# A change to a kernel

A Trainium2 kernel in raw Bass. Each change is traced through the code before it is run; then its result is given, and at the end why.

## The inputs

The reference program's inputs, by name, type and shape:

~~~text
x: float32 [8, 256, 256]
ctx_1024: float32 [8, 120, 256]
L0_attn_Wq: float32 [256, 1024]
L0_attn_Wk: float32 [256, 1024]
L0_attn_Wv: float32 [256, 1024]
L0_attn_Wo: float32 [1024, 256]
L0_attn_bo: float32 [256]
L0_xattn_Wq: float32 [256, 256]
L0_xattn_Wk: float32 [256, 256]
L0_xattn_Wv: float32 [256, 256]
L0_xattn_gru_wih: float32 [768, 256]
L0_xattn_gru_whh: float32 [768, 256]
L0_xattn_gru_bih: float32 [768]
L0_xattn_gru_bhh: float32 [768]
L0_xattn_slot_norm_w: float32 [256]
L0_xattn_input_norm_w: float32 [256]
L0_ffn_gate_w: float32 [256, 8]
L0_ffn_gate_b: float32 [8]
L0_ffn_sh_w1: float32 [256, 1024]
L0_ffn_sh_b1: float32 [1024]
L0_ffn_sh_w2: float32 [1024, 256]
L0_ffn_sh_b2: float32 [256]
L0_ffn_ew1: float32 [8, 256, 1024]
L0_ffn_eb1: float32 [8, 1024]
L0_ffn_ew2: float32 [8, 1024, 256]
L0_ffn_eb2: float32 [8, 256]
~~~

## The kernel

This version passes the check below. Parts that the changes do not touch are left out, as marked.

~~~python
import itertools
from contextlib import ExitStack
import concourse.bass as bass
from concourse import mybir
F32 = mybir.dt.float32
F16 = mybir.dt.float16
BF16 = mybir.dt.bfloat16
U32 = mybir.dt.uint32
I32 = mybir.dt.int32
ALU = mybir.AluOpType
ACT = mybir.ActivationFunctionType
AX = mybir.AxisListType.X
P = 128
WS = 64.0
# ... lines 15 to 20 left out
HILO = ((0, 0), (0, 1), (1, 0))
# ... lines 22 to 24 left out
        mm = pe.matmul(out, w, x, start=first and n == 0, stop=last and n == len(products) - 1, **kw)
    return mm
def decoder_layer(nc, a, out):
    PE, SC, VE, PO, SY = nc.tensor, nc.scalar, nc.vector, nc.gpsimd, nc.sync
    NB, S, D = a["x"].shape
    M = a["ctx_1024"].shape[1]
    INNER = a["L0_attn_Wq"].shape[1]
    HD = 64
    E, _, I = a["L0_ffn_ew1"].shape
    T = NB * S
    NT, DC, IC = T // P, D // P, I // P
    PAIRS = INNER // P
    ITEMS = NB * PAIRS
    DOUBLES = PAIRS // 2
    STAGES = NB * DOUBLES
    G3 = 3 * D
    GT = 512
    NG = T // GT
    BG = GT // S
    ITERS = 3
    STEPS = ITERS * NG
    TG = GT // P
    NTILE = 2 * T // P + E - 1
    SCALE = float(HD) ** -0.5
    XSCALE = float(D) ** -0.5
    top = ExitStack()
    with top:
        def sb(ctx, name, shape, dt=F32):
            return ctx.enter_context(nc.sbuf_tensor(name, shape, dt))
        def sem(name):
            return top.enter_context(nc.semaphore(name))
        STAGED = 3
        ps = top.enter_context(nc.psum_tensor("ps", [P, 8, 512], F32))
        ident = sb(top, "ident", [P, P])
        ones = sb(top, "ones", [P, P])
        one_f16 = sb(top, "one_f16", [P, 1], F16)
        one_h = one_f16[:, 0:1]
# ... lines 62 to 64 left out
        xs = sb(top, "xs", [P, NT, D])
        dst = sb(top, "dst", [P, NTILE], I32)
        xT = sb(top, "xT", [P, NG, 2, DC, GT], F16)
        slots = sb(top, "slots", [P, NG, DC, GT])
        sw = sb(top, "sw", [P, 8 * I], F16)
        xg = sb(top, "xg", [P, 2, D + 2])
# ... lines 71 to 75 left out
        b2s = sb(top, "b2s", [P, D])
# ... lines 77 to 86 left out
        def part(t, at, n, dt=F32):
            v = t if t.dtype == dt else t.bitcast(dt)
            size = 2 if dt == F16 else 4
            return v[:, at // size:at // size + n]
# ... lines 91 to 93 left out
        rows_x = nc.dram_tensor("rows_x", [P + T, D + 2], F32, kind="Internal").ap()
        back_y = nc.dram_tensor("back_y", [P + T, D], F32, kind="Internal").ap()
        SHARED_PIECES = 4
        PIECES = SHARED_PIECES + 4 * E
        halves = nc.dram_tensor("halves", [PIECES, P, 2 * I], F16, kind="Internal").ap()
        const_fill, const_cut, const_ve = sem("const_fill"), sem("const_cut"), sem("const_ve")
        zeroed = sem("zeroed")
        def constants_pool():
            PO.memset(ident[:, :], 0.0).then_inc(const_fill, 1)
            PO.wait_ge(const_fill, 1)
            PO.affine_select(out=ident[:, :], in_=ident[:, :], compare_op=ALU.not_equal, fill=1.0, base=0,
                             pattern=[[-1, P]], channel_multiplier=1).then_inc(const_cut, 1)
            PO.memset(mask[:, :], 0.0).then_inc(const_fill, 1)
            PO.memset(one_h, 1.0)
            PO.memset(ones[:, :], 1.0).then_inc(const_fill, 1)
            PO.memset(powh[:, :], -0.5).then_inc(const_fill, 1)
            PO.wait_ge(const_fill, 4)
# ... lines 111 to 117 stand in the diff
            VE.wait_ge(const_fill, 6)
            VE.tensor_copy(iota_r[:, :], iotai[:, :]).then_inc(const_ve, 1)
# ... lines 120 to 122 left out
        wn = [part(sw_flat, 6 * I * i, 6 * D).rearrange("p (g n) -> p g n", n=D) for i in range(2)]
        wk, wq = (part(sw_flat, 12 * I + 2 * I * i, DC * D).rearrange("p (c n) -> p c n", c=DC) for i in range(2))
        wv = part(slots_flat, 4 * NB * D, DC * D).rearrange("p (c n) -> p c n", c=DC)
        ctxt = part(slots_flat, 0, NB * D).rearrange("p (b n) -> p b n", b=NB)
# ... lines 127 to 150 left out
        wst = [sb(held, f"wst{i}", [P, DC * INNER]) for i in range(4)]
# ... lines 152 to 213 left out
        def prep_vector(n):
            bank = ps[:, 6, :]
            VE.wait_ge(xw_mm, n + 1)
            if n < TURNS:
# ... lines 218 to 225 left out
                else:
                    VE.tensor_scalar(cols(whh[0]), src, WS, None, ALU.mult).then_inc(xw_hi, 1)
                    VE.wait_ge(xw_hi, s + 1)
                    VE.scalar_tensor_tensor(cols(whh[1]), src, WS, cols(whh[0]), ALU.mult,
                                            ALU.subtract).then_inc(xw_out, 1)
# ... lines 231 to 234 left out
            elif n < FOLDS:
# ... lines 236 to 239 left out
                else:
                    VE.tensor_copy(wb[:, r, D:G3], bank).then_inc(xw_out, 1)
            else:
# ... lines 243 to 246 left out
                VE.scalar_tensor_tensor(kq[1][:, d, m], bank[:, 0:half], snw[:, d:d + 1], kq[0][:, d, m], ALU.mult,
                                        ALU.subtract).then_inc(xw_out, 1)
        def context_biases():
# ... lines 250 to 254 left out
            VE.tensor_scalar(snw[:, :], nw[:, 1, :], XSCALE * WS, None, ALU.mult).then_inc(bias_done, 1)
            VE.wait_ge(bias_done, 4)
        def context_squares(b):
            if b == 0:
                SC.wait_ge(xw_in, 16 * NLOAD)
                SC.wait_ge(w_lo, 10)
# ... lines 261 to 280 left out
        def folded_low(q):
            src, parts, r, cols, scale = FOLDED[q]
            VE.wait_ge(c_made, 1 + q + 1)
            VE.scalar_tensor_tensor(parts[1][:, r, cols], src[:, r, cols], scale, parts[0][:, r, cols], ALU.mult,
                                    ALU.subtract).then_inc(xw_out, 1)
        def vw_bank(i):
            return (6, 0, 2, 3, 1, 2, 3, 1, 0)[i] if i <= 2 * 4 else i % 4
        def vw_tensor(i):
# ... lines 289 to 293 left out
                PE.wait_ge(h_out, SHARES_MADE - KEYS)
                PE.wait_ge(xw_out, KEYS + len(FOLDED))
# ... lines 296 to 302 stand in the diff
            rows, cols = slice(b * M, (b + 1) * M), slice(k * 3 * P, (k + 1) * 3 * P)
            mm = split_matmuls(PE, ps[0:M, vw_bank(i), 0:3 * P], [
                ([pnh[h][:, r, rows] for h in range(2)], [wbh[h][:, r, cols] for h in range(2)]) for r in range(DC)])
# ... lines 306 to 308 left out
        def vw_high(i):
            SC.wait_ge(vw_mm, i + 1)
            SC.copy(vw_part(i, 0), ps[0:M, vw_bank(i), 0:3 * P]).then_inc(vw_hi, 1)
        def vw_low(i):
            VE.wait_ge(vw_hi, i + 1)
            VE.tensor_tensor(vw_part(i, 1), ps[0:M, vw_bank(i), 0:3 * P], vw_part(i, 0), ALU.subtract).then_inc(vw_lo, 1)
# ... lines 315 to 332 left out
        def high_part(n):
# ... lines 334 to 339 left out
            SC.copy(sh[n % NG][0][:, :, :], slots[:, n % NG, :, :]).then_inc(h_hi, 1)
# ... lines 341 to 373 left out
        def low_part(n):
# ... lines 375 to 377 left out
            VE.tensor_tensor(sh[n % NG][1][:, :, :], slots[:, n % NG, :, :], sh[n % NG][0][:, :, :],
                             ALU.subtract).then_inc(h_lo, 1)
# ... lines 380 to 385 left out
        def slot_root(n):
            PO.wait_ge(r_msq, meaned(n))
            if n >= 1:
# ... lines 389 to 402 stand in the diff
            mv = sb(c, "mv", [P, 2, 2])
            ve = sb(c, "ve", [P, 2])
            rstd = sb(c, "rstd", [P, 2])
            warm = sb(c, "warm", [P, 1])
            piece = [sb(c, f"piece{u}", [P, I]) for u in range(STAGED)]
            parted = [sb(c, f"parted{u}", [P, 2 * I], F16) for u in range(STAGED)]
# ... lines 409 to 416 stand in the diff
                sem(k) for k in ("qk_mm", "v_mm", "s_mm", "p_turned", "o_mm", "y_mm"))
# ... lines 418 to 426 stand in the diff
            FIRST_COLS = INNER // 2
# ... lines 428 to 434 left out
            def query_tile(t):
                return slice(0, P) if t == 0 else slice(P, 3 * P)
# ... lines 437 to 446 left out
            LOW_SHARES = 4
            PIECES_EARLY = 3
# ... lines 449 to 451 left out
            low_shares, high_at, made = {}, {}, 0
# ... lines 453 to 460 left out
            assert made == LOW_SHARES * PIECES
# ... lines 462 to 467 left out
            def piece_place(q):
                src = piece_source(q)
                return piece[q % STAGED][:, :].rearrange("p (k n) -> p k n", k=src.shape[1])
            def piece_part(q, i):
                k = IC // 2 if q >= SHARED_PIECES and q % 4 >= DC else 1
                return parted[q % STAGED][:, :].rearrange("p (k i n) -> p k i n", k=k, i=2)[:, :, i, :]
            def like_part(q):
                k = IC // 2 if q >= SHARED_PIECES and q % 4 >= DC else 1
                return piece[q % STAGED][:, :].rearrange("p (k n) -> p k n", k=k)
            def piece_high(q):
                SC.wait_ge(p_in[q % STAGED], 16 * (q // STAGED + 1))
                if q >= STAGED:
                    SC.wait_ge(p_out[q % STAGED], 16 * (q // STAGED))
                SC.mul(piece_part(q, 0), like_part(q), WS).then_inc(p_hi, 1)
            def piece_low(n):
                q, at = n // LOW_SHARES, n % LOW_SHARES
                if at == 0:
                    VE.wait_ge(p_hi, q + 1)
                def share(v):
                    if v.shape[1] == LOW_SHARES:
                        return v[:, at, :]
                    return v[:, 0, at * I // LOW_SHARES:(at + 1) * I // LOW_SHARES]
                VE.scalar_tensor_tensor(share(piece_part(q, 1)), share(like_part(q)), WS, share(piece_part(q, 0)), ALU.mult,
                                        ALU.subtract).then_inc(p_lo, 1)
            def piece_load(q):
                if q >= STAGED:
                    SY.wait_ge(p_lo, LOW_SHARES * (q - STAGED + 1))
                SY.dma_start(piece_place(q), piece_source(q)).then_inc(p_in[q % STAGED], 16)
# ... lines 496 to 501 stand in the diff
                into = [w[:, :].rearrange("p (c n) -> p c n", c=DC) for w in wst]
                SY.dma_start(xs[:, 0:2, :], xv[:, 0:2, :]).then_inc(x_in[0], 16)
                SY.dma_start(into[WQ][:, :, 0:FIRST_COLS], wv["q"][:, :, 0:FIRST_COLS]).then_inc(w_in[WQ], 16)
                SY.dma_start(into[WV][:, :, 0:FIRST_COLS], wv["v"][:, :, 0:FIRST_COLS]).then_inc(w_in[WV], 16)
                for n, k in ((WQ, "q"), (WK, "k"), (WV, "v")):
                    SY.dma_start(into[n][:, :, FIRST_COLS:INNER], wv[k][:, :, FIRST_COLS:INNER]).then_inc(w_rest, 16)
                SY.dma_start(wst[WO][:, :].rearrange("p (s n) -> p s n", s=PAIRS),
                             a["L0_attn_Wo"].rearrange("(s p) n -> p s n", p=P)).then_inc(w_in[WO], 16)
                bo_row = a["L0_attn_bo"].rearrange("(o d) -> o d", o=1)
                SY.dma_start(bo[:, :], bo_row.broadcast_to((P, D))).then_inc(bo_in, 16)
                SY.dma_start(xs[:, 4:NT, :], xv[:, 4:NT, :]).then_inc(x_in[2], 16)
                for q in range(PIECES_EARLY):
# ... lines 514 to 526 stand in the diff
                xv = a["x"].rearrange("b (t p) d -> p (b t) d", p=P)
                wv = {k: a[f"L0_attn_W{k}"].rearrange("(c p) n -> p c n", p=P) for k in "qkv"}
                into = [w[:, :].rearrange("p (c n) -> p c n", c=DC) for w in wst]
                SC.dma_start(into[WK][:, :, 0:FIRST_COLS], wv["k"][:, :, 0:FIRST_COLS]).then_inc(w_in[WK], 16)
                SC.dma_start(xs[:, 2:4, :], xv[:, 2:4, :]).then_inc(x_in[1], 16)
                SC.wait_ge(const_fill, 4)
                SC.activation(warm[:, :], powh[:, 0:1], ACT.Exp)
            def attention_pool():
                def normalise(m, p):
                    u = m % 2
                    PO.wait_ge(recip, 2 * m + p + 1)
                    for h in (2 * p, 2 * p + 1):
# ... lines 539 to 545 stand in the diff
                    rows = xs[:, 2 * b:2 * b + 2, :]
                    PO.tensor_tensor(rows, rows, bo[:, :].unsqueeze(1).broadcast_to((P, 2, D)),
# ... lines 548 to 551 left out
                for j in range(FIRST, LAST + 1):
                    if j >= 0 and j % DOUBLES == 0 and j // DOUBLES < NB:
                        add_bias(j // DOUBLES)
# ... lines 555 to 560 stand in the diff
                        context_root()
                    for q in FOLDED_AT.get(j, ()):
# ... lines 563 to 566 left out
                PO.wait_ge(zeroed, 32)
            def attention_tensor():
                def turn_inputs(b):
                    PE.wait_ge(x_in[min(b, 2)], 16)
# ... lines 571 to 574 left out
                    for ch in range(DC):
                        for t in range(S // P):
                            tr = PE.transpose(ps[:, bank, ch * S + t * P:ch * S + t * P + P],
# ... lines 578 to 592 stand in the diff
                        PE.wait_ge(qk_out, n)
                    if n % PAIRS == 0:
                        PE.wait_ge(x_hi, b + 1)
                        PE.wait_ge(x_lo, b + 1)
                    for k in range(2):
                        if n == 0:
                            PE.wait_ge(w_lo, k + 1)
                        if n == PAIRS // 2:
                            PE.wait_ge(w_lo, k + 4)
                        w = [[wqkv[h][:, ch, k, cols] for h in range(2)] for ch in range(DC)]
                        x = [[batch_xT(h, b)[:, ch, :] for h in range(2)] for ch in range(DC)]
# ... lines 604 to 613 stand in the diff
                                mm = PE.matmul(ps[:, 2 + 2 * p + h, query_tile(t)], qk[p][r, 0, t * P:t * P + P],
# ... lines 615 to 629 stand in the diff
                    if m == 0:
                        PE.wait_ge(w_lo, 3)
                    if m >= 2:
                        PE.wait_ge(o_hi, m - 1)
# ... lines 634 to 639 stand in the diff
                        x = [[batch_xT(h, b)[:, ch, t * P:t * P + P] for h in range(2)] for ch in range(DC)]
                        w = [[wqkv[h][:, ch, 2, at:at + 2 * P] for h in range(2)] for ch in range(DC)]
                        mm = split_matmuls(PE, ps[:, 1, t * 2 * P:(t + 1) * 2 * P], list(zip(x, w)))
                    mm.then_inc(v_mm, 1)
                def output_projection(m):
                    b, slot = m // DOUBLES, 2 * (m % DOUBLES)
                    PE.wait_ge(o_lo, m + 1)
                    PE.wait_ge(o_hi, m + 1)
                    if b == 0:
                        PE.wait_ge(w_lo, 7 + slot // 2)
# ... lines 650 to 696 left out
            def attention_scalar():
# ... lines 698 to 702 left out
                def weight_high(i):
                    n, h = CUTS[i]
                    if n == WO or h == 0:
                        SC.wait_ge(w_in[n], 16)
                    else:
                        SC.wait_ge(w_rest, 48)
                    hi = wqkv[0][:, :, n, :] if n < 3 else wo[0][:, :, :]
                    src = wst[n][:, :].rearrange("p (c n) -> p c n", c=DC if n < 3 else PAIRS)
                    SC.mul(weight_part(hi, n, h), weight_part(src, n, h), WS).then_inc(w_hi, 1)
                def exponentials(m, p):
                    u = m % 2
                    for h in (2 * p, 2 * p + 1):
                        SC.wait_ge(masked, 8 * m + 2 * (h + 1))
                        for t in range(2):
                            at = prob[u][:, h, query_tile(t)]
                            SC.activation(at, at, ACT.Exp, bias=nmx[u][:, h, t:t + 1], scale=-1.0,
                                          accum_out=den[u][:, h, t:t + 1]).then_inc(exped, 1)
                def queries_keys(n):
                    SC.wait_ge(qk_mm, n + 1)
                    if n >= 2:
# ... lines 723 to 744 stand in the diff
                inputs_high(1)
                weight_high(2)
                for j in range(FIRST, LAST + 1):
                    if 0 <= j < STAGES:
                        values_out(j)
                    if 0 <= j + 1 < STAGES:
# ... lines 751 to 760 left out
                    if 0 < j < STAGES - 2:
                        queries_keys(2 * (j + 2))
                    if 0 <= j < STAGES:
                        probs_turned(j)
                    for q in high_at.get(j, ()):
# ... lines 766 to 768 left out
                        context_squares(2 * (j - SHARES) + 1)
                    if share_at(j) is not None and share_at(j) >= KEYS:
# ... lines 771 to 776 stand in the diff
                        high_part(0)
                    if batch_turned(j) is not None:
# ... lines 779 to 785 left out
            def attention_vector():
                def inputs_low(b):
                    VE.wait_ge(x_hi, b + 1)
                    bank = input_bank(b)
                    VE.tensor_tensor(batch_xT(1, b),
                                     ps[:, bank, :].rearrange("p (c t) -> p c t", c=DC),
                                     batch_xT(0, b), ALU.subtract).then_inc(x_lo, 1)
                def weight_low(i):
                    n, h = CUTS[i]
                    VE.wait_ge(w_hi, i + 1)
                    hi, lo = ((w[:, :, n, :] for w in wqkv) if n < 3 else (w[:, :, :] for w in wo))
                    src = wst[n][:, :].rearrange("p (c n) -> p c n", c=DC if n < 3 else PAIRS)
                    VE.scalar_tensor_tensor(weight_part(lo, n, h), weight_part(src, n, h), WS, weight_part(hi, n, h),
                                            ALU.mult, ALU.subtract).then_inc(w_lo, 1)
                def masks(m, p):
# ... lines 801 to 807 stand in the diff
                            VE.tensor_tensor_reduce(prob[u][:, h, r], ps[:, 2 + h, r], mask[:, r], -SCALE, HIGHEST,
                                                    ALU.add, ALU.min, nmx[u][:, h, t:t + 1]).then_inc(masked, 1)
                def reciprocals(m, p):
# ... lines 811 to 826 stand in the diff
                    VE.wait_ge(y_mm, SHARES * (b + 1))
                    VE.scalar_tensor_tensor(rows, ps[:, 7, :].rearrange("p (t n) -> p t n", n=D), 1 / WS, rows, ALU.mult,
                                            ALU.add).then_inc(y_added, 1)
                    VE.wait_ge(y_added, b + 1)
                    for t in range(2):
                        VE.bn_stats(bst[:, t, :], xs[:, 2 * b + t, :]).then_inc(y_stat, 1)
# ... lines 833 to 840 left out
                def first_norm(b):
                    VE.wait_ge(y_rstd, b + 1)
                    for t in range(2):
                        row = xs[:, 2 * b + t, :]
                        VE.tensor_scalar(row, row, mv[:, t, 0:1], rstd[:, t:t + 1], ALU.subtract,
# ... lines 846 to 848 left out
                weight_low(1)
                inputs_low(1)
# ... lines 851 to 856 stand in the diff
                    if j == LAST:
                        vw_low(0)
                        vw_low(1)
                    for n in low_shares.get((j, 0), ()):
                        piece_low(n)
                    if 0 <= j + 1 < STAGES:
# ... lines 863 to 870 stand in the diff
                        first_norm(batch_ending(j - 1))
                    share = share_at(j)
                    if share is not None and share < KEYS:
                        prep_vector(share)
                    for q in FOLDED_AT.get(j - 1, ()):
                        folded_low(q)
                    for i in LOW_AT.get(j, ()):
                        weight_low(i)
                    for n in low_shares.get((j, 1), ()):
# ... lines 880 to 916 left out
        tri, earlier, lg = (mask[:, k * P:(k + 1) * P] for k in range(3))
# ... lines 918 to 921 left out
        def norm_back(g):
# ... lines 923 to 925 left out
            for t in range(TG):
                for ch in range(DC):
                    at = (t % 2) * D + ch * P
# ... lines 929 to 931 left out
        def norm_sum(g):
            rows = xs[:, g * TG:(g + 1) * TG, :]
            VE.wait_ge(n_back, g + 1)
            VE.tensor_tensor(rows, ps[:, norm_pair(g):norm_pair(g) + 2, :].rearrange("p b (t d) -> p (b t) d", d=D),
                             rows, ALU.add).then_inc(n_sum, 1)
# ... lines 937 to 1437 left out
        with ExitStack() as c:
# ... lines 1439 to 1457 left out
            def route(*shape):
# ... lines 1459 to 1461 left out
                at = [next(route_at) for _ in range(n)][0]
# ... lines 1463 to 1471 left out
            slot, top_w = route(2, NT), route(NT, 2)
# ... lines 1473 to 1475 left out
            behind, places, turn_at = route(1), route(P), route(NT)
# ... lines 1477 to 1497 left out
            rows_out = [sem(f"rows_out{u}") for u in range(2)]
# ... lines 1499 to 1505 stand in the diff
            MF = MS - IC
# ... lines 1507 to 1510 left out
            def gather(i):
                PO.indirect_dma_start(xg[:, i % 2, :], None, rows_x,
                                      bass.IndirectOffsetOnAxis(ap=dst[:, i:i + 1], axis=0)).then_inc(rows_in[i % 2], 16)
            def store_tokens(g):
                SY.wait_ge(n_norm, TG * (g + 1))
                SY.dma_start(rows_x[P + g * GT:P + (g + 1) * GT, 0:D].rearrange("(t p) d -> p t d", p=P),
                             xs[:, g * TG:(g + 1) * TG, :]).then_inc(x_stored, 16)
            BASES = (0, 1, NG - 1, 2)
            def store_base(g):
                SY.wait_ge(O_sum, BASES.index(g) + 1)
                SY.dma_start(back_y[P + g * GT:P + (g + 1) * GT, :].rearrange("(t p) d -> p t d", p=P),
                             xs[:, g * TG:(g + 1) * TG, :] if g == NG - 1 else shared[g]).then_inc(
# ... lines 1523 to 1528 left out
            def ffn_sync():
                SY.wait_ge(s_out, 2 * STEPS)
                for e in range(E):
                    for k in range(2):
# ... lines 1533 to 1536 left out
                        for p in (q, q + 1):
                            SY.wait_ge(p_out[p % STAGED], 16 * (p // STAGED + 1))
                        home = e1[:, e, :, :, :].rearrange("p c i n -> p c (i n)") if k == 0 else e2[
                            :, e, :, :, :].rearrange("p (h b) i n -> p h (b i n)", h=2)
                        SY.dma_start(home, halves[q:q + 2].rearrange("q p n -> p q n")).then_inc(e_in, 16)
# ... lines 1542 to 1552 left out
            def number_constants():
# ... lines 1554 to 1556 left out
                PO.iota(turns, pattern=[[P, NT]], base=0, channel_multiplier=0).then_inc(made, 1)
                PO.iota(pos, pattern=[[1, P]], base=0, channel_multiplier=0).then_inc(made, 1)
                PO.iota(tok, pattern=[[P, NT]], base=1, channel_multiplier=1).then_inc(made, 1)
# ... lines 1560 to 1565 left out
            def ffn_pool():
                def hidden_low(m):
# ... lines 1568 to 1570 left out
                    PO.tensor_tensor(hh[m % 3][1], hf[m % 2], hh[m % 3][0], ALU.subtract).then_inc(H_low, 1)
# ... lines 1572 to 1586 left out
            def experts_from(engine, i):
                _, values = nc.values_load_multi_w_load_instructions(
# ... lines 1589 to 1846 left out
            def shared_base(g):
                rows = xs[:, g * TG:(g + 1) * TG, :]
# ... lines 1849 to 1896 left out
            def experts_pool():
# ... lines 1898 to 1907 left out
                PO.tensor_scalar(ident_up, ident[:, :], WS, None, ALU.mult).then_inc(made, 1)
# ... lines 1909 to 1915 left out
            CT = 2
            CHUNKS = NT // CT
            EARLY = NT - TG
# ... lines 1919 to 1922 left out
            def experts_tensor():
# ... lines 1924 to 1930 left out
                def down_chunk(i, e, k):
# ... lines 1932 to 1934 left out
                    yield PE.matmul(ps[:, 4 + u, 0:D], he[u][1][:, k, :], w[:, 0:D], start=False, stop=k == IC - 1,
                                    skip_group_check=True)
# ... lines 1937 to 1965 left out
                def add_sums():
# ... lines 1967 to 1973 stand in the diff
                    for n in range(2):
# ... lines 1975 to 2002 left out
            def experts_scalar():
                def turned(i):
# ... lines 2005 to 2007 left out
                    SC.copy(xgT[i % 2][0], ps[:, 7, 0:D].rearrange("p (c t) -> p c t", c=DC)).then_inc(g_hi, 1)
                def front(i):
# ... lines 2010 to 2018 left out
                    SC.copy(he[i % 2][0], zf.rearrange("p (k t) -> p k t", k=IC)).then_inc(U_hi, 1)
# ... lines 2020 to 2040 left out
            def experts_vector():
                def turned(i):
# ... lines 2043 to 2045 left out
                    VE.tensor_tensor(xgT[i % 2][1], ps[:, 7, 0:D].rearrange("p (c t) -> p c t", c=DC), xgT[i % 2][0],
                                     ALU.subtract).then_inc(g_lo, 1)
                    u, col = i % 2, slice(i, i + 1)
                    VE.tensor_tensor(picked[:, col], xg[:, u, D:D + 1], choice[0][:, col], ALU.mult).then_inc(picks, 1)
# ... lines 2050 to 2062 left out
                def hidden_low(i):
                    VE.wait_ge(U_hi, i + 1)
                    VE.tensor_tensor(he[i % 2][1], zf.rearrange("p (k t) -> p k t", k=IC), he[i % 2][0],
                                     ALU.subtract).then_inc(U_lo, 1)
# ... lines 2067 to 2101 left out
                        late_low(MF + i - (NTILE - 2))
            def late_low(m):
# ... lines 2104 to 2112 stand in the diff
                for q in (0, 1, *range(EARLY // CT, CHUNKS), *range(2, EARLY // CT)):
                    combine_load(SY, q)
                ov = out.rearrange("b (t p) d -> p (b t) d", p=P)
                for q in range(CHUNKS):
                    if q < EARLY // CT:
                        SY.wait_ge(f_norm, CT * (q + 1))
                    else:
                        SY.wait_ge(f_late, CT * (q + 1) - EARLY)
                    SY.dma_start(ov[:, q * CT:(q + 1) * CT, :], xs[:, q * CT:(q + 1) * CT, :]).then_inc(stored, 16)
                SY.wait_ge(stored, 16 * CHUNKS)
            def sums(t):
                late = t - EARLY
                return xs[:, t, :] if late < 0 else ps[:, down_bank(NG - 1) + late // 2, late % 2 * D:late % 2 * D + D]
            FOURS = EARLY // TG
            FOUR_ROOTED = 4
            def combine_vector():
# ... lines 2129 to 2135 stand in the diff
                        VE.bn_aggr(mv3[:, t, :], st3[:, t, :]).then_inc(f_stat, 1)
                for m in range(MF + 2, MS - 1):
# ... lines 2138 to 2142 left out
                for n in range(TG // CT):
                    first = EARLY + CT * n
# ... lines 2145 to 2147 left out
                    VE.wait_ge(f_stat, done + 2 * CT)
# ... lines 2149 to 2155 left out
            def combine_pool():
# ... lines 2157 to 2165 left out
                for n in range(TG // CT):
                    u = slice(EARLY + CT * n, EARLY + CT * n + CT)
                    PO.wait_ge(f_stat, 2 * EARLY + (2 * CT + 1) * (n + 1))
                    PO.tensor_tensor(rs3[:, u], ve3[:, u], powh[:, 0:CT], ALU.pow).then_inc(f_rstd, 1)
# ... lines 2170 to 2204 left out
~~~

## The check

Each version is built for the chip and then run in the instruction-level simulator with its race detector on. The run must end, and the outputs must be finite and agree with the reference within bounds. A version can fail by a data race, a semaphore race, a deadlock, NaN or inf, wrong values, a read of memory that it has not written, or a refusal by the build. The simulator fills memory that was never written with NaN and refuses most reads of bytes that still belong to an earlier tile.

## Change 1, to the kernel above

~~~diff
--- before.py
+++ after.py
@@ -111,7 +111,7 @@
             for at in (0, 2 * P):
                 PO.affine_select(out=mask[:, at:at + P], in_=mask[:, at:at + P], compare_op=ALU.is_ge, fill=-1e9 / SCALE, base=0,
                                  pattern=[[-1, P]], channel_multiplier=1).then_inc(const_cut, 1)
-            PO.memset(zrow[:, :], 0.0).then_inc(const_fill, 1)
+            PO.memset(zrow, 0.0).then_inc(const_fill, 1)
             PO.iota(iotai[:, :], pattern=[[-1, E]], base=E, channel_multiplier=0).then_inc(const_fill, 1)
             PO.iota(ramp_i[:, :], pattern=[[1, NTILE]], base=0, channel_multiplier=0).then_inc(const_fill, 1)
         def constants_vector():
@@ -296,7 +296,7 @@
             elif i == 1:
                 PE.wait_ge(qk_out, ITEMS)
             elif i < 4:
-                PE.wait_ge(pT_out, 2 * STAGES)
+                PE.wait_ge(masked, 8 * STAGES)
             else:
                 PE.wait_ge(o_hi, STAGES)
                 PE.wait_ge(o_lo, STAGES)
@@ -389,14 +389,19 @@
                 PO.wait_ge(rb_mm, n)
             PO.tensor_tensor(rms[:, :], msq[:, :], powh[:, 0:TG], ALU.pow).then_inc(r_pow, 1)
         p_out = [sem(f"p_out{u}") for u in range(STAGED)]
+        loaded = [sem(f"loaded{q}") for q in range(NT // 2)]
+        w_in, x_in = loaded[0:4], loaded[4:7]
         with ExitStack() as c:
             wo = [sb(c, f"wo{i}", [P, PAIRS, D], F16) for i in range(2)]
-            bo = sb(c, "bo", [P, D])
-            zrow = sb(c, "zrow", [P, D + 2])
+            bo = b2s
+            zrow = xg[:, 0, :]
             qk = [part(slots_flat, 4 * 3 * DC * GT + 8 * S * i, 2 * S).rearrange("p (k t) -> p k t", k=2) for i in range(2)]
-            v_sb = [sb(c, f"v{i}", [P, S // P, 2, P]) for i in range(2)]
+            v_sb = [v.rearrange("p (k n) -> p k n", n=P) for v in (xg[:, 1, 0:S], part(wst[0], 4 * DC * G3, S))]
+            v_parts = [[sb(c, f"v{i}_{h}", [P, S // P, P], F16) for h in range(2)] for i in range(2)]
             prob = [sb(c, f"prob{i}", [P, 4, 384]) for i in range(2)]
-            pT = sb(c, "pT", [P, 4, 384])
+            pT = sb(c, "pT", [P, 2, 384])
+            p_parts = sb(c, "p_parts", [P, 2, 2, 384], F16)
+            pT_parts = [sb(c, f"pT_parts{u}", [P, 2, 2, 3, P], F16) for u in range(2)]
             oT = [sb(c, f"oT{i}", [P, PAIRS, S], F16) for i in range(2)]
             nmx, den, rden = ([sb(c, f"{k}{u}", [P, 4, 2]) for u in range(2)] for k in ("nmx", "den", "rden"))
             bst = sb(c, "bst", [P, 2, 6])
@@ -409,8 +414,6 @@
             bo_in = sem("bo_in")
             p_in = [sem(f"p_in{u}") for u in range(STAGED)]
             p_hi, p_lo = sem("p_hi"), sem("p_lo")
-            w_in = [sem(f"w_in{i}") for i in range(4)]
-            x_in = [sem(f"x_in{i}") for i in range(3)]
             w_rest, w_hi, w_lo, bo_added = sem("w_rest"), sem("w_hi"), sem("w_lo"), sem("bo_added")
             x_turned, x_hi, x_lo = sem("x_turned"), sem("x_hi"), sem("x_lo")
             qk_mm, v_mm, s_mm, p_turned, o_mm, y_mm = (
@@ -418,9 +421,13 @@
             qk_out, v_out, masked, exped = (sem(k) for k in ("qk_out", "v_out", "masked", "exped"))
             recip, normed, pT_out, o_hi, o_lo = (
                 sem(k) for k in ("recip", "normed", "pT_out", "o_hi", "o_lo"))
+            v_hi, v_lo, prob_hi, prob_lo = (sem(k) for k in ("v_hi", "v_lo", "prob_hi", "prob_lo"))
+            parts_turned = [sem(f"parts_turned{u}") for u in range(2)]
             y_added, y_stat, y_rstd, y_out = (sem(k) for k in ("y_added", "y_stat", "y_rstd", "y_out"))
             nc.all_engine_barrier()
             FIRST, LAST = -2, STAGES
+            P_UP, V_UP = 4096.0, 8.0
+            O_UP = P_UP * V_UP
             X_EARLY = 2
             SHARES = PAIRS // 2
             WQ, WK, WV, WO = range(4)
@@ -496,6 +503,15 @@
             def piece_store(q):
                 SY.wait_ge(p_lo, LOW_SHARES * (q + 1))
                 SY.dma_start(halves[q], parted[q % STAGED][:, :]).then_inc(p_out[q % STAGED], 16)
+            def turned_parts(engine, m):
+                engine.wait_ge(parts_turned[m % 2], 16 * (m // 2 + 1))
+            def turn_parts(m):
+                SY.wait_ge(prob_lo, m + 1)
+                if m >= 2:
+                    SY.wait_ge(o_mm, m - 1)
+                SY.dma_start_transpose(
+                    out=pT_parts[m % 2][:, :, :, :, :].rearrange("p i h k q -> p (i h k) q"),
+                    in_=p_parts[:, :, :, :].rearrange("p i h n -> p (i h n)")).then_inc(parts_turned[m % 2], 16)
             def attention_sync():
                 xv = a["x"].rearrange("b (t p) d -> p (b t) d", p=P)
                 wv = {k: a[f"L0_attn_W{k}"].rearrange("(c p) n -> p c n", p=P) for k in "qkv"}
@@ -514,13 +530,17 @@
                     piece_load(q)
                 context_loads()
                 SY.wait_ge(const_fill, 5)
-                SY.dma_start(rows_x[0:P, :], zrow[:, :]).then_inc(zeroed, 16)
+                SY.dma_start(rows_x[0:P, :], zrow).then_inc(zeroed, 16)
                 SY.dma_start(back_y[0:P, :], zrow[:, 0:D]).then_inc(zeroed, 16)
-                for q in range(PIECES + STAGED - 1):
-                    if PIECES_EARLY <= q < PIECES:
-                        piece_load(q)
-                    if q >= STAGED - 1:
-                        piece_store(q - STAGED + 1)
+                for j in range(-1, STAGES):
+                    for place in range(3):
+                        if place == 1 and j + 1 < STAGES:
+                            turn_parts(j + 1)
+                        for n in low_shares.get((j, place), ()):
+                            if n % LOW_SHARES == LOW_SHARES - 1:
+                                if n // LOW_SHARES + STAGED < PIECES:
+                                    piece_load(n // LOW_SHARES + STAGED)
+                                piece_store(n // LOW_SHARES)
                 for q in range(PIECES - STAGED, PIECES):
                     SY.wait_ge(p_out[q % STAGED], 16 * (q // STAGED + 1))
             def attention_loads():
@@ -539,7 +559,11 @@
                         for t in range(2):
                             r = query_tile(t)
                             PO.tensor_scalar(prob[u][:, h, r], prob[u][:, h, r], rden[u][:, h, t:t + 1],
-                                             1.0, ALU.mult, ALU.mult).then_inc(normed, 1)
+                                             P_UP if p == 0 else O_UP, ALU.mult, ALU.mult).then_inc(normed, 1)
+                def probs_low(m):
+                    PO.wait_ge(prob_hi, m + 1)
+                    PO.tensor_tensor(p_parts[:, 1, :, :], prob[m % 2][:, 0:2, :], p_parts[:, 0, :, :],
+                                     ALU.subtract).then_inc(prob_lo, 1)
                 def add_bias(b):
                     PO.wait_ge(x_turned, b + 1)
                     PO.wait_ge(bo_in, 16)
@@ -555,6 +579,7 @@
                     if 0 <= j + 1 < STAGES:
                         normalise(j + 1, 0)
                         normalise(j + 1, 1)
+                        probs_low(j + 1)
                     if batch_ending(j) is not None and j < LAST:
                         root(batch_ending(j))
                     if j == 8:
@@ -578,15 +603,14 @@
                                               xs[:, 2 * b + t, ch * P:ch * P + P], ident[:, :])
                     tr.then_inc(x_turned, 1)
                 def turn_prob(m):
-                    for p in range(2):
-                        if m + 1 < STAGES:
-                            PE.wait_ge(masked, 8 * (m + 1) + 4 * (p + 1))
-                        PE.wait_ge(normed, 8 * m + 4 * (p + 1))
-                        for h in (2 * p, 2 * p + 1):
-                            for blk in range(3):
-                                mm = PE.transpose(ps[:, 2 + h, blk * P:blk * P + P],
-                                                  prob[m % 2][:, h, blk * P:blk * P + P], ident[:, :])
-                        mm.then_inc(p_turned, 1)
+                    if m + 1 < STAGES:
+                        PE.wait_ge(masked, 8 * (m + 2))
+                    PE.wait_ge(normed, 8 * (m + 1))
+                    for h in (2, 3):
+                        for blk in range(3):
+                            mm = PE.transpose(ps[:, 2 + h, blk * P:blk * P + P],
+                                              prob[m % 2][:, h, blk * P:blk * P + P], ident[:, :])
+                    mm.then_inc(p_turned, 1)
                 def project_qk(n):
                     b, cols = n // PAIRS, slice(n % PAIRS * P, n % PAIRS * P + P)
                     if n >= 1:
@@ -604,10 +628,12 @@
                         mm = split_matmuls(PE, ps[:, 0, k * S:(k + 1) * S], list(zip(w, x)))
                     mm.then_inc(qk_mm, 1)
                 def scores(m):
-                    if m >= 2:
-                        PE.wait_ge(pT_out, 2 * (m - 1))
+                    if m >= 1:
+                        PE.wait_ge(masked, 8 * m)
                     for p in range(2):
                         PE.wait_ge(qk_out, 2 * m + p + 1)
+                        if p == 1 and m >= 2:
+                            PE.wait_ge(pT_out, m - 1)
                         for t in range(2):
                             for h in range(2):
                                 r = slice(HD * h, HD * h + HD)
@@ -615,15 +641,23 @@
                                                qk[p][r, 1, 0:(t + 1) * P], start=True, stop=True)
                         mm.then_inc(s_mm, 1)
                 def weigh_values(m):
-                    PE.wait_ge(pT_out, 2 * (m + 1))
                     PE.wait_ge(v_out, min(m + 2, STAGES))
-                    for p in range(2):
-                        for t, key, at in ((0, 0, 0), (1, 0, P), (1, 1, 2 * P)):
+                    PE.wait_ge(v_lo, min(m + 2, STAGES))
+                    turned_parts(PE, m)
+                    for blk, (t, key) in enumerate(((0, 0), (1, 0), (1, 1))):
+                        for n, (i, j) in enumerate(HILO):
                             for h in range(2):
                                 r = slice(HD * h, HD * h + HD)
-                                mm = PE.matmul(ps[r, 1, (2 * p + t) * P:(2 * p + t) * P + P], v_sb[m % 2][:, key, p, r],
-                                               pT[:, 2 * p + h, at:at + P], start=key == 0, stop=key == t,
-                                               skip_group_check=True)
+                                PE.matmul(ps[r, 1, t * P:t * P + P], v_parts[m % 2][i][:, key, r],
+                                          pT_parts[m % 2][:, j, h, blk, :], start=key == 0 and n == 0,
+                                          stop=key == t and n == len(HILO) - 1, skip_group_check=True)
+                    PE.wait_ge(pT_out, m + 1)
+                    for t, key, at in ((0, 0, 0), (1, 0, P), (1, 1, 2 * P)):
+                        for h in range(2):
+                            r = slice(HD * h, HD * h + HD)
+                            mm = PE.matmul(ps[r, 1, (2 + t) * P:(2 + t) * P + P], v_sb[m % 2][:, key, r],
+                                           pT[:, h, at:at + P], start=key == 0, stop=key == t,
+                                           skip_group_check=True)
                     mm.then_inc(o_mm, 1)
                 def project_v(m):
                     b, at = m // DOUBLES, m % DOUBLES * 2 * P
@@ -634,6 +668,7 @@
                         PE.wait_ge(o_lo, m - 1)
                     elif m == 1:
                         PE.wait_ge(v_out, 1)
+                        PE.wait_ge(v_lo, 1)
                     if m == DOUBLES // 2:
                         PE.wait_ge(w_lo, 6)
                     for t in range(S // P):
@@ -723,22 +758,31 @@
                         SC.wait_ge(s_mm, n - 1)
                     SC.mul(qk[n % 2][:, :, :], ps[:, 0, :].rearrange("p (k t) -> p k t", k=2), 1 / WS).then_inc(qk_out, 1)
                 def probs_turned(m):
-                    SC.wait_ge(p_turned, 2 * m + 2)
+                    SC.wait_ge(p_turned, m + 1)
                     if m >= 1:
                         SC.wait_ge(o_mm, m)
-                    SC.copy(pT[:, 2:4, :], ps[:, 4:6, 0:384]).then_inc(pT_out, 1)
+                    SC.copy(pT[:, :, :], ps[:, 4:6, 0:384]).then_inc(pT_out, 1)
+                def probs_high(m):
+                    SC.wait_ge(normed, 8 * m + 4)
+                    if m >= 1:
+                        turned_parts(SC, m - 1)
+                    SC.copy(p_parts[:, 0, :, :], prob[m % 2][:, 0:2, :]).then_inc(prob_hi, 1)
                 def values_out(m):
                     SC.wait_ge(v_mm, m + 1)
                     if m >= 2:
                         SC.wait_ge(o_mm, m - 1)
-                    SC.mul(v_sb[m % 2][:, :, :, :], ps[:, 1, :].rearrange("p (t m n) -> p t m n", t=2, m=2),
-                           1 / WS).then_inc(v_out, 1)
+                    v = ps[:, 1, :].rearrange("p (t m n) -> p m t n", t=2, m=2)
+                    if m == 1:
+                        SC.wait_ge(w_lo, 4)
+                    SC.mul(v_sb[m % 2], v[:, 1, :, :], 1 / WS).then_inc(v_out, 1)
+                    SC.mul(v_parts[m % 2][0][:, :, :], v[:, 0, :, :], V_UP / WS).then_inc(v_hi, 1)
                 def heads_high(m):
                     slot, b = 2 * (m % DOUBLES), m // DOUBLES
                     SC.wait_ge(o_mm, m + 1)
                     if b >= 1:
                         SC.wait_ge(y_mm, (b - 1) * SHARES + slot // 2 + 1)
-                    SC.copy(oT[0][:, slot:slot + 2, :].rearrange("p s q -> p (s q)"), ps[:, 1, :]).then_inc(o_hi, 1)
+                    SC.mul(oT[0][:, slot:slot + 2, :].rearrange("p s q -> p (s q)"), ps[:, 1, :],
+                           1 / O_UP).then_inc(o_hi, 1)
                 inputs_high(0)
                 weight_high(0)
                 weight_high(1)
@@ -771,6 +815,8 @@
                         prep_scalar(share_at(j), 6)
                     for i in HIGH_AT.get(j, ()):
                         weight_high(i)
+                    if 0 <= j + 1 < STAGES:
+                        probs_high(j + 1)
                     if j + 2 < STAGES:
                         queries_keys(2 * (j + 2) + 1)
                     if j == LAST - 1:
@@ -801,7 +847,8 @@
                     u = m % 2
                     VE.wait_ge(s_mm, 2 * m + p + 1)
                     if p == 0 and m >= 2:
-                        VE.wait_ge(p_turned, 2 * (m - 1))
+                        VE.wait_ge(p_turned, m - 1)
+                        VE.wait_ge(prob_lo, m - 1)
                     for h in (2 * p, 2 * p + 1):
                         for t in range(2):
                             r = query_tile(t)
@@ -811,16 +858,18 @@
                     u, h = m % 2, slice(2 * p, 2 * p + 2)
                     VE.wait_ge(exped, 8 * m + 4 * (p + 1))
                     VE.reciprocal(rden[u][:, h, :], den[u][:, h, :]).then_inc(recip, 1)
-                def probs_turned(m):
-                    VE.wait_ge(p_turned, 2 * m + 1)
-                    if m >= 1:
-                        VE.wait_ge(o_mm, m)
-                    VE.tensor_copy(pT[:, 0:2, :], ps[:, 2:4, 0:384]).then_inc(pT_out, 1)
+                def values_low(m):
+                    VE.wait_ge(v_hi, m + 1)
+                    if m >= 2:
+                        VE.wait_ge(o_mm, m - 1)
+                    v = ps[:, 1, :].rearrange("p (t m n) -> p m t n", t=2, m=2)[:, 0, :, :]
+                    VE.scalar_tensor_tensor(v_parts[m % 2][1][:, :, :], v, V_UP / WS, v_parts[m % 2][0][:, :, :], ALU.mult,
+                                            ALU.subtract).then_inc(v_lo, 1)
                 def heads_low(m):
                     slot = 2 * (m % DOUBLES)
                     hi, lo = (oT[i][:, slot:slot + 2, :].rearrange("p s q -> p (s q)") for i in range(2))
                     VE.wait_ge(o_hi, m + 1)
-                    VE.tensor_tensor(lo, ps[:, 1, :], hi, ALU.subtract).then_inc(o_lo, 1)
+                    VE.scalar_tensor_tensor(lo, ps[:, 1, :], 1 / O_UP, hi, ALU.mult, ALU.subtract).then_inc(o_lo, 1)
                 def add_projection(b):
                     rows = xs[:, 2 * b:2 * b + 2, :]
                     VE.wait_ge(bo_added, b + 1)
@@ -851,6 +900,8 @@
                 weight_low(2)
                 VE.wait_ge(const_cut, 3)
                 for j in range(FIRST, LAST + 1):
+                    if 0 <= j < STAGES:
+                        values_low(j)
                     if 0 <= j + 1 < STAGES:
                         masks(j + 1, 0)
                         masks(j + 1, 1)
@@ -863,8 +914,6 @@
                         reciprocals(j + 1, 0)
                     if 0 <= j - 1 < STAGES:
                         heads_low(j - 1)
-                    if 0 <= j < STAGES:
-                        probs_turned(j)
                     if 0 <= j + 1 < STAGES:
                         reciprocals(j + 1, 1)
                     if batch_ending(j - 1) is not None and j - 1 < LAST:
@@ -1499,7 +1548,6 @@
             g_turned2, g_hi, g_lo = sem("g_turned2"), sem("g_hi"), sem("g_lo")
             U_mm, U_bias, U_gelu, U_hi, U_lo, D_mm, D_out = (
                 sem(k) for k in ("U_mm", "U_bias", "U_gelu", "U_hi", "U_lo", "D_mm", "D_out"))
-            gathered = [sem(f"gathered{q}") for q in range(NT // 2)]
             f_stat, f_rstd, f_norm, f_late, stored = (
                 sem(k) for k in ("f_stat", "f_rstd", "f_norm", "f_late", "stored"))
             MS = NG * IC
@@ -1967,7 +2015,7 @@
                     PE.wait_ge(made, 18)
                     for t in range(TG):
                         if t % CT == 0:
-                            PE.wait_ge(gathered[(EARLY + t) // CT], 16)
+                            combine_loaded(PE, (EARLY + t) // CT)
                         PE.matmul(ps[:, down_bank(NG - 1) + t // 2, t % 2 * D:t % 2 * D + D], ident_up, xs[:, EARLY + t, :],
                                   start=False, stop=False, skip_group_check=True)
                 def last_downs():
@@ -2104,9 +2152,11 @@
                 VE.wait_ge(H_hi, m + 1)
                 VE.wait_ge(O_mm, m - 2)
                 VE.tensor_tensor(hh[m % 3][1], hf[m % 2], hh[m % 3][0], ALU.subtract).then_inc(H_late, 1)
+            def combine_loaded(engine, q):
+                engine.wait_ge(loaded[q], 32 if q < len(w_in) + len(x_in) else 16)
             def combine_load(engine, q):
                 rows = back_y[P + q * CT * P:P + (q + 1) * CT * P, :].rearrange("(t p) d -> p t d", p=P)
-                engine.dma_start(xs[:, q * CT:(q + 1) * CT, :], rows).then_inc(gathered[q], 16)
+                engine.dma_start(xs[:, q * CT:(q + 1) * CT, :], rows).then_inc(loaded[q], 16)
             def combine_sync():
                 SY.wait_ge(rows_out[0], 16 * ((NTILE + 1) // 2))
                 SY.wait_ge(rows_out[1], 16 * (NTILE // 2))
@@ -2129,7 +2179,7 @@
                 def statistics(tiles, done):
                     for t in tiles:
                         if t < EARLY and t % CT == 0:
-                            VE.wait_ge(gathered[t // CT], 16)
+                            combine_loaded(VE, t // CT)
                         VE.bn_stats(st3[:, t, :], sums(t)).then_inc(f_stat, 1)
                     VE.wait_ge(f_stat, done + len(tiles))
                     for t in tiles:
~~~

### Trace

1. The hunks in order.
 - `zrow` becomes an AP.
 - `vw_tensor` for i = 2, 3 waits on `masked`.
 - `loaded` (NT//2 semaphores) is cut into `w_in` and `x_in`, and replaces `gathered`.
 - `bo` aliases `b2s`, `zrow` aliases `xg[:, 0]`, and `v_sb` aliases `xg[:, 1]` and bytes of `wst[0]`.
 - `pT` is halved; `v_parts`, `p_parts` and `pT_parts` are new.
 - New semaphores: `v_hi, v_lo, prob_hi, prob_lo, parts_turned[2]`. New scales: `P_UP, V_UP, O_UP`.
 - SY gains `turn_parts` (DMA transpose) and a new piece loop. PO gains `probs_low`.
 - PE changes: `turn_prob` only for heads 2, 3 (banks 4, 5), `scores` waits, `weigh_values` in two forms, `project_v` wait.
 - SC changes: `probs_turned`, `probs_high`, `values_out`, `heads_high`. VE changes: `masks` waits, `values_low`, `heads_low`; `probs_turned` is dropped.
 - `combine_loaded` waits 32 or 16.

2. Sizes. `norm_sum` views two 512-column banks as TG = 4 rows of D, so D = 256, DC = 2. The 384-wide probabilities and bank halves give S = 256. `BASES` has four entries, so NG = 4, T = 2048, NT = 16, NB = 8. `w_lo, 7 + slot // 2` with `w_lo, 10` as the full count gives DOUBLES = 4, PAIRS = 8, INNER = 1024, STAGES = 32. `loaded` has 8 entries; slices 0:4 and 4:7 fit.

3. Aliases. `xg` rows hold 258 floats: `zrow` needs 258, `v_sb[0]` needs 256, in different rows. `v_sb[1]` starts at byte 4*2*768 = 6144 of `wst[0]` (8192 bytes) and ends at 7168. As `(c n)` those bytes are c = 1, n = 512..767, in WQ's second half. Does stage 1 overwrite it before it is cut? `if m == 1: SC.wait_ge(w_lo, 4)` covers this: 1 to 3 are the first halves and `w_lo, k + 4` makes 4 the rest of Q. `project_qk(4)` needs that count before stage 2, so it arrives in time. Other late users of `wst[0]` and the load of `b2s` are left out.

4. `zrow` still gives the fifth `const_fill`: ident 1, mask 2, ones 3, powh 4, zrow 5. SY waits 5. `PO.wait_ge(zeroed, 32)` ends both DMA reads before a gather writes `xg`.

5. Space. Freed: 1024 + 1032 + 4096 + 3072 = 9224 bytes. Added: v_parts 2048, p_parts 3072, pT_parts 6144, in all 11264. Growth is 2040 bytes; the total cannot be formed. Semaphores: 15 removed, 14 added.

6. Transpose. Input is fp16 [128, 1536], output [128, 12, 128]; 1536 = 2*2*3*128, and chunk (i, h, blk) matches `pT_parts[...][:, j, h, blk, :]`. The Trainium skill asks for a 2-byte dtype, an SBUF destination, an HWDGE engine and a partition count that is a multiple of 16. All hold, and only SY transposes in the printed lines, so no second stream corrupts it.

7. `p_parts` lifetime. m = 0: SC waits `normed` 4, copies; PO waits `prob_hi` 1, writes the low half, `prob_lo` 1; SY transposes into slot 0. m = 1: `turned_parts(SC, 0)` waits `parts_turned[0]` 16 before overwriting. m = 2: SY waits `o_mm` 1, so stage 0 has read slot 0. m = 31: waits `prob_lo` 32, `o_mm` 30. PO's own write-to-read on `prob` passes through `normed` 8m+4 and `prob_hi`. Each semaphore's next DMA is issued after PE consumed the earlier one. Closed.

8. `prob` reuse. `masks(m, 0)` overwrites slot m%2, last read by stage m-2: PE (`p_turned` m-1), and SC and PO (`prob_lo` m-1). Both waits stand.

9. Banks 2 to 5. Banks 2, 3 hold only scores; `scores(m)` waits `masked` 8m. Banks 4, 5 also take `turn_prob(m-2)`, read by SC; p = 1 waits `pT_out` m-1, which is stage m-2. `turn_prob(m)` waits `masked` 8(m+2), so scores m+1 were read. For m = 31 the last `normed` covers it. `vw_tensor` 2, 3 use banks 2, 3, last read by VE at `masked` 256. This closes the changed wait too.

10. Bank 1. Does a start flag clear an open group? Block 0 (t = 0) finishes before block 1 starts t = 1; block 2 adds with start False. The heads use partitions 0-63 and 64-127, separate quadrants. The second loop starts after these groups close. `first_mm` clears bits but keeps data, so finished columns survive.

11. Bank 1 readers. SC reads twice, then `v_hi`; VE waits `v_hi`; PE waits `v_out` and `v_lo` m+2 before `weigh_values(m)`. `project_v(1)` waits `v_lo` 1; later ones follow a weigh which already waited. `heads_low` follows `o_hi`. No two engines meet there. The v buffers are guarded by `o_mm` m-1.

12. Scales. p = 0: 4096·P times 8·V = 32768·PV. p = 1: prob 32768, v_sb unscaled, the same. Both head copies divide by 32768. A probability of at most 1 gives 4096 in fp16, within range. The missing low-low product is the usual `HILO` omission.

13. Deadlock. VE's `values_low(j)` now precedes `masks(j+1)`. If PE ran `turn_prob(j)` before `project_v(j)`, it would be a cycle. The PE loop is in left-out lines; SC already places `values_out(j)` first in its iteration, and from j = 2 on `project_v(j)` waits for heads of j-2, so an early place is consistent. `probs_high(j+1)` needs `reciprocals(j+1, 0)`, which VE issues before `heads_low`. SY's turn at place 1 needs SC's end of iteration j; `weigh_values(j+1)` comes later.

14. Piece loop. Early loads are 0..2, and finishing piece q loads q+3, so each piece is loaded once and stored once if all shares fall in j = -1..31 and places 0..2. The `low_shares` building is left out. A `piece_high` in SC needing a load behind the same iteration's transpose would hang; `high_at` is also left out.

15. `loaded`. w_in and x_in each get one 16, combine adds 16: 32 for q < 7, 16 for q = 7. The old waits for 16 come long before the second DMA, through attention and expert chains. Printed uses of `gathered` are all renamed.

16. The printed lines show no fault. The riskiest new access is the transpose reading and refilling `p_parts` and `pT_parts`, closed by `turned_parts(SC, m - 1)` and `SY.wait_ge(o_mm, m - 1)`. The remaining risk is a cycle through the unseen PE order or piece schedule, then an unseen user of the aliased bytes. A pass is expected.

Verdict before the run: it passes the check (chance of passing: 69 in 100).

### Result

The version passed the check. It also gave the right result on a Trainium2 chip.

## Why change 1 passed

A near version failed with a data race:

~~~text
PsumBankConflict: PSUM bank conflict (core 0): DVE READ(ps) and the earlier Activation READ(ps) both use PSUM bank 1, partitions 0-31, and nothing orders them: the earlier instruction is Activation instruction #26 and engine DVE is only synchronized with Activation instructions through #25.
Prior Instruction I-385 : ACT Activation out=[dt.float32@v0_set:[[256, 128], [1, 256]]] in=[dt.float32@ps_set+640:[[4096, 128], [256, 2], [1, 128]], 0, 0.015625, 0] func=ActivationFunctionType.Identity  update:S[v_out]++1
[cut]
~~~

From that version to this one (the hunks that bear on the fault; 8 others are left out):

~~~diff
--- before.py
+++ after.py
@@ -774,6 +773,8 @@
                         SC.wait_ge(o_mm, m - 1)
                     v = ps[:, 1, :].rearrange("p (t m n) -> p m t n", t=2, m=2)
+                    if m == 1:
+                        SC.wait_ge(w_lo, 4)
+                    SC.mul(v_sb[m % 2], v[:, 1, :, :], 1 / WS).then_inc(v_out, 1)
                     SC.mul(v_parts[m % 2][0][:, :, :], v[:, 0, :, :], V_UP / WS).then_inc(v_hi, 1)
-                    SC.mul(v_sb[m % 2][:, :, :], v[:, 1, :, :], 1 / WS).then_inc(v_out, 1)
                 def heads_high(m):
                     slot, b = 2 * (m % DOUBLES), m // DOUBLES
~~~

The tightest new place is PSUM bank 1 after `project_v(m)`. ScalarE reads it twice in `values_out`, and VectorE reads it once in `values_low`, whose only wait on ScalarE is `VE.wait_ge(v_hi, m + 1)`.

Here the `v_out` multiply comes first and `.then_inc(v_hi, 1)` sits on the second. ScalarE is strict FIFO and an engine-attached increment fires on completion (skill pages), so `v_hi` covers both reads.

The near version had the two multiplies swapped. Its message names Activation I-385, input `ps_set+640`. With 512 columns a bank, that is bank 1, column 128, the `v[:, 1, :, :]` half, and it updates `v_out`. DVE was ordered only through Activation #25, the `v_hi` multiply, while #26 could still be reading. The DVE instruction's own line is cut; `values_low` is the likely one.

The rule is in the message and in the Trainium skill's PSUM page: two engines may not access one bank × quadrant together, even when both read and the columns are disjoint. The near version on a chip: not run.

The other eight hunks are not printed. The message's `v0_set` shows that the near version still gave `v_sb[0]` a tensor of its own, which does not order these reads. `SC.wait_ge(w_lo, 4)` precedes both multiplies at m = 1, guarding the aliased `wst[0]` bytes.

The trace in hindsight. The forecast was right. Step 11 decided it: "SC reads twice, then `v_hi`; VE waits `v_hi`" is the order that the near version lacked, though the last step ranked the transpose buffers as riskier. Recounted: 9224 bytes freed, 11264 added, growth 2040; 15 semaphores removed, 14 added; alias bytes 6144 to 7168. Step 6 did not test the 32-byte SBUF alignment. Steps 3, 5, 13 and 14 rested on left-out lines: late users of `wst[0]` and `b2s`, the space total, the PE loop order, and the `low_shares` and `high_at` schedules. The pass settles those for the build and simulator; the chip run gave the right result too.

To carry over. When one engine reads a PSUM bank in several instructions and a second engine then reads that bank, check that the wait covers the first engine's last read, even if the columns are disjoint.
